# Tensor-engine start-up: warm-up length and the hand-over from weight preparation to the attention pipeline

A Trainium2 kernel in raw Bass, reviewed for correctness before it was run.

## The reference

~~~python
import numpy as np
import jax
import jax.numpy as jnp
def _softmax(x, axis=-1):
    return jax.nn.softmax(x, axis=axis)
def _gelu(x):
    return jax.nn.gelu(x, approximate=True)
def _silu(x):
    return jax.nn.silu(x)
def _sigmoid(x):
    return jax.nn.sigmoid(x)
def _layernorm(x, axis=-1, eps=1e-05):
    m = jnp.mean(x, axis=axis, keepdims=True)
    v = jnp.var(x, axis=axis, keepdims=True)
    return (x - m) / jnp.sqrt(v + eps)
def _scatter_add(tgt, idx, src, axis=0):
    return tgt.at[idx].add(src)
def _segment_sum(src, seg, n):
    return jax.ops.segment_sum(src, seg, n)
kernel_name = 'mk_xattn_ffn_d1_seqx_r4_a3f61a'
def setup_inputs(seed: int=0):
    np.random.seed(seed)
    _w = jnp.asarray
    def _rec_inputs():
        import jax
        import jax.numpy as jnp
        _rk = jax.random.key(seed)
        x = -0.0002928 + 1 * jax.random.normal(jax.random.fold_in(_rk, 1), (2, 1024, 256), jnp.float32)
        _lenS = 1024 - jax.random.randint(jax.random.fold_in(_rk, 7), (2,), 0, max(1, 1024 // 4) + 1, jnp.int32)
        _lenS2 = 64 - jax.random.randint(jax.random.fold_in(_rk, 8), (2,), 0, max(1, 64 // 4) + 1, jnp.int32)
        _ctx_1024P = jax.random.normal(jax.random.fold_in(_rk, 11), (2, 16, 256), jnp.float32)
        _ctx_1024c = jax.random.dirichlet(jax.random.fold_in(_rk, 511), 0.3 * jnp.ones((16,), jnp.float32), (2, 64))
        _ctx_1024t = jnp.einsum('bsk,bkd->bsd', _ctx_1024c, _ctx_1024P)
        _ctx_1024t = _ctx_1024t * jax.lax.rsqrt(jnp.mean(jnp.square(_ctx_1024t)) + 1e-12) * 0.953939
        ctx_1024 = -1.39393e-06 + 0.999914 * (_ctx_1024t + 0.3 * jax.random.normal(jax.random.fold_in(_rk, 611), (2, 64, 256), jnp.float32))
        return (x, ctx_1024)
    x, ctx_1024 = _rec_inputs()
    def _L0_xattn_setup():
        import jax, jax.numpy as jnp
        import numpy as np
        B, S, C = (2, 512, 256)
        H, D = (16, 64)
        key = jax.random.key(seed)
        ks = jax.random.split(key, 8)
        scale_in = 1.0 / np.sqrt(C)
        scale_hd = 1.0 / np.sqrt(H * D)
        return {'inputs_q': jax.random.normal(ks[0], (B, S, C), jnp.float32), 'inputs_kv': jax.random.normal(ks[1], (B, S, C), jnp.float32), 'is_training': 0, 'Wq': jax.random.normal(ks[2], (C, H, D), jnp.float32) * scale_in, 'Wk': jax.random.normal(ks[3], (C, H, D), jnp.float32) * scale_in, 'Wv': jax.random.normal(ks[4], (C, H, D), jnp.float32) * scale_in, 'Wth1': jax.random.normal(ks[5], (H, H), jnp.float32) / np.sqrt(H), 'Wth2': jax.random.normal(ks[6], (H, H), jnp.float32) / np.sqrt(H), 'Wo': jax.random.normal(ks[7], (H, D, C), jnp.float32) * scale_hd}
    _L0_xattn_all = _L0_xattn_setup()
    _L0_xattn_in = {k: v for k, v in _L0_xattn_all.items() if k in ('Wq', 'Wk', 'Wv', 'Wth1', 'Wth2', 'Wo')}
    del _L0_xattn_all
    def _L0_ffn_setup():
        import jax, jax.numpy as jnp
        import numpy as np
        LN_EPS = 1e-05
        def layer_norm(x, g, b):
            mu = jnp.mean(x, axis=-1, keepdims=True)
            var = jnp.var(x, axis=-1, keepdims=True)
            return (x - mu) / jnp.sqrt(var + LN_EPS) * g + b
        def balanced_assignment(scores):
            T, E = scores.shape
            C = T // E
            taken = jnp.zeros((T,), dtype=bool)
            parts = []
            for e in range(E):
                s = jnp.where(taken, -jnp.inf, scores[:, e])
                _, idx = jax.lax.top_k(s, C)
                parts.append(idx)
                taken = taken.at[idx].set(True)
            return jnp.concatenate(parts)
        key = jax.random.key(seed)
        ks = jax.random.split(key, 4)
        B, S, D, F, E = (4, 512, 256, 1024, 8)
        return {'x': jax.random.normal(ks[0], (B, S, D), dtype=jnp.float32), 'centroids': jax.random.normal(ks[1], (E, D), dtype=jnp.float32) * 0.1, 'ln_g': jnp.ones((D,), dtype=jnp.float32), 'ln_b': jnp.zeros((D,), dtype=jnp.float32), 'w1': jax.random.normal(ks[2], (E, D, F), dtype=jnp.float32) * 0.02, 'b1': jnp.zeros((E, F), dtype=jnp.float32), 'w2': jax.random.normal(ks[3], (E, F, D), dtype=jnp.float32) * 0.02, 'b2': jnp.zeros((E, D), dtype=jnp.float32)}
    _L0_ffn_all = _L0_ffn_setup()
    _L0_ffn_in = {k: v for k, v in _L0_ffn_all.items() if k in ('centroids', 'ln_g', 'ln_b', 'w1', 'b1', 'w2', 'b2')}
    del _L0_ffn_all
    return {'x': x, 'ctx_1024': ctx_1024, 'L0_xattn_Wq': _L0_xattn_in['Wq'], 'L0_xattn_Wk': _L0_xattn_in['Wk'], 'L0_xattn_Wv': _L0_xattn_in['Wv'], 'L0_xattn_Wth1': _L0_xattn_in['Wth1'], 'L0_xattn_Wth2': _L0_xattn_in['Wth2'], 'L0_xattn_Wo': _L0_xattn_in['Wo'], 'L0_ffn_centroids': _L0_ffn_in['centroids'], 'L0_ffn_ln_g': _L0_ffn_in['ln_g'], 'L0_ffn_ln_b': _L0_ffn_in['ln_b'], 'L0_ffn_w1': _L0_ffn_in['w1'], 'L0_ffn_b1': _L0_ffn_in['b1'], 'L0_ffn_w2': _L0_ffn_in['w2'], 'L0_ffn_b2': _L0_ffn_in['b2']}
def reference(x, ctx_1024, L0_xattn_Wq, L0_xattn_Wk, L0_xattn_Wv, L0_xattn_Wth1, L0_xattn_Wth2, L0_xattn_Wo, L0_ffn_centroids, L0_ffn_ln_g, L0_ffn_ln_b, L0_ffn_w1, L0_ffn_b1, L0_ffn_w2, L0_ffn_b2):
    import jax
    import jax.numpy as jnp
    def _L0_xattn_ref(inputs_q, inputs_kv, is_training, Wq, Wk, Wv, Wth1, Wth2, Wo):
        import jax, jax.numpy as jnp
        import numpy as np
        B, S, C = (2, 512, 256)
        H, D = (16, 64)
        q = jnp.einsum('bqc,chd->bqhd', inputs_q, Wq) / jnp.sqrt(jnp.asarray(D, inputs_q.dtype))
        k = jnp.einsum('bkc,chd->bkhd', inputs_kv, Wk)
        v = jnp.einsum('bkc,chd->bkhd', inputs_kv, Wv)
        attn = jnp.einsum('bqhd,bkhd->bhqk', q, k)
        attn = jnp.einsum('bhqk,hi->biqk', attn, Wth1)
        attn = jax.nn.softmax(attn, axis=-1)
        attn = jnp.einsum('bhqk,hi->biqk', attn, Wth2)
        out = jnp.einsum('bhqk,bkhd->bqhd', attn, v)
        return jnp.einsum('bqhd,hdc->bqc', out, Wo)
    def _L0_ffn_ref(x, centroids, ln_g, ln_b, w1, b1, w2, b2):
        import jax, jax.numpy as jnp
        import numpy as np
        LN_EPS = 1e-05
        def layer_norm(x, g, b):
            mu = jnp.mean(x, axis=-1, keepdims=True)
            var = jnp.var(x, axis=-1, keepdims=True)
            return (x - mu) / jnp.sqrt(var + LN_EPS) * g + b
        def balanced_assignment(scores):
            T, E = scores.shape
            C = T // E
            taken = jnp.zeros((T,), dtype=bool)
            parts = []
            for e in range(E):
                s = jnp.where(taken, -jnp.inf, scores[:, e])
                _, idx = jax.lax.top_k(s, C)
                parts.append(idx)
                taken = taken.at[idx].set(True)
            return jnp.concatenate(parts)
        D = x.shape[-1]
        feat = x.reshape(-1, D)
        T = feat.shape[0]
        E = centroids.shape[0]
        C = T // E
        norm = layer_norm(feat, ln_g, ln_b)
        scores = jax.lax.stop_gradient(norm @ centroids.T)
        sort_by_expert = balanced_assignment(scores)
        routed = feat[sort_by_expert].reshape(E, C, D)
        h = layer_norm(routed, ln_g, ln_b)
        h = jax.nn.gelu(jnp.einsum('ecd,edf->ecf', h, w1) + b1[:, None, :])
        h = jnp.einsum('ecf,efd->ecd', h, w2) + b2[:, None, :]
        out = routed + h
        inv = jnp.zeros((T,), dtype=jnp.int32).at[sort_by_expert].set(jnp.arange(T, dtype=jnp.int32))
        return out.reshape(T, D)[inv].reshape(x.shape)
    x = x + _L0_xattn_ref(_layernorm(x, axis=-1), ctx_1024, 0, L0_xattn_Wq, L0_xattn_Wk, L0_xattn_Wv, L0_xattn_Wth1, L0_xattn_Wth2, L0_xattn_Wo)
    x = x + _L0_ffn_ref(_layernorm(x, axis=-1), L0_ffn_centroids, L0_ffn_ln_g, L0_ffn_ln_b, L0_ffn_w1, L0_ffn_b1, L0_ffn_w2, L0_ffn_b2)
    return x
_drawn_inputs = setup_inputs
def setup_inputs(seed=0):
    import zlib
    import numpy as np
    out = dict(_drawn_inputs(seed))
    spreads = {'L0_ffn_ln_g': (1.0, 0.2),
     'L0_ffn_ln_b': (0.0, 0.8),
     'L0_ffn_b1': (0.0, 0.466),
     'L0_ffn_b2': (0.0, 0.1)}
    factors = {}
    for name, (base, spread) in spreads.items():
        noise = np.random.default_rng([zlib.crc32(name.encode()), seed]).standard_normal(out[name].shape)
        drawn = base * np.exp(spread * noise) if base else spread * noise
        out[name] = jnp.asarray(drawn.astype(out[name].dtype))
    for name, factor in factors.items():
        out[name] = (out[name] * factor).astype(out[name].dtype)
    return out
~~~

## The kernel before

This version passed the check below.

Parts that the change does not touch are left out, as marked.

~~~python
import concourse.bass as bass
from concourse import mybir
from contextlib import ExitStack
P = 128
B, Q, C = 2, 1024, 256
K, H, D = 64, 16, 64
T = B * Q // P
CC = C // P
HD = H * D
K8 = 8
KG = K // K8
GROUPS = B * KG
COLS = H * K
E, F = 8, 1024
FC = F // P
CAP = B * Q // E
ST = CAP // P
ROUNDS, BITS = 8, 4
TH = 2 ** BITS - 1
DIRECT = 3
BASE = 2.0 ** 23
BASE_BITS = 0x4B000000
LO = 16
EPS = 1e-5
WARM = 18
TAKEN = -3.0e38
C_ID, C_TRI, C_I8, C_IOTA, C_TOK, C_SM, C_EX, C_W, C_END = 0, 128, 256, 264, 280, 312, 328, 456, 584
def build(nc, x, ctxT, wqT, wk, wv, wo, wth1, wth2T, centT, gb, w1, b1, w2, b2, consts, iconsts, out):
    f32, f32r, bf16, i32 = mybir.dt.float32, mybir.dt.float32r, mybir.dt.bfloat16, mybir.dt.int32
    ALU, ACT, AX = mybir.AluOpType, mybir.ActivationFunctionType, mybir.AxisListType
    ds = bass.ds
    rows_dram = nc.dram_tensor("rows_scratch", (B * Q, 2 * C), f32, kind="Internal").ap()
    with ExitStack() as top:
        def sb(name, shape, dt=f32, ctx=top):
            return ctx.enter_context(nc.sbuf_tensor(name, shape, dt))
        def sem(name):
            return top.enter_context(nc.semaphore(name))
        bank = [top.enter_context(nc.psum_tensor(f"bank{i}", [P, 512], f32)) for i in range(8)]
        cst = sb("cst", [P, C_END])
        ics = sb("ics", [P, ROUNDS * TH + 1], i32)
        tri_b = sb("tri_b", [P, P], bf16)
        ones_b = sb("ones_b", [P, 4 * P], bf16)
        cent = sb("cent", [P, CC, E])
        gbs = sb("gbs", [P, 2, CC])
        b1s = sb("b1s", [P, E * FC])
        b2s = sb("b2s", [P, E, C])
        mhalf = sb("mhalf", [P, T])
        ident = cst[:, C_ID:C_ID + P]
        iota = cst[:, C_IOTA:C_IOTA + LO]
        tok = cst[:, C_TOK:C_TOK + 2 * T].rearrange("p (t a) -> p t a", a=2)
        smask = cst[:, C_SM:C_SM + LO]
        expand = cst[0:LO, C_EX:C_EX + P]
        step_w = cst[:, C_W:C_W + ROUNDS * (TH + 1)].rearrange("p (r j) -> p r j", r=ROUNDS)
        xs = sb("xs", [P, T, C])
        Am = sb("Am", [P, 2, B, CC, COLS], f32r)
        Bm = sb("Bm", [P, 2, GROUPS, C], f32r)
        bst = sb("bst", [P, T, 6])
        mv1 = sb("mv1", [P, T, 2])
        r1 = sb("r1", [P, T])
        nmr = sb("nmr", [P, T])
        mxh = sb("mxh", [P, 2, 2, H])
        mx = sb("mx", [P, 2, H])
        sm = sb("sm", [P, 2, H])
        rs = sb("rs", [P, 2, H])
        bst2 = sb("bst2", [P, 2, 6])
        mv2 = sb("mv2", [P, 2, 2])
        sc = sb("sc", [P, 2, 8])
        S = sb("S", [P, E, T])
        M = sb("M", [P, T])
        pen = sb("pen", [P, T])
        Mpre = sb("Mpre", [P, T])
        cmpb = sb("cmpb", [P, TH, T], bf16)
        cntb = sb("cntb", [P, TH + 1], bf16)
        ok = sb("ok", [P, TH + 1])
        acc = sb("acc", [P, 1])
        shi = sb("shi", [P, 1], i32)
        neg = sb("neg", [P, 1], i32)
        bits = sb("bits", [P, 2], i32)
        pre = sb("pre", [P, TH], i32)
        cand = sb("cand", [P, TH], i32)
        GE = sb("GE", [P, 2 * T], bf16)
        INC = sb("INC", [P, 2 * T], bf16)
        one_b = sb("one_b", [P, 2 * T], bf16)
        SEL = sb("SEL", [P, T])
        SLT = sb("SLT", [P, 2 * T])
        slot = sb("slot", [P, T], i32)
        shl = sb("shl", [P, 2, T], i32)
        Loh = sb("Loh", [P, T, LO], bf16)
        Hoh = sb("Hoh", [P, T, LO])
        Htk = sb("Htk", [P, T, 2, LO], bf16)
        Rt = sb("Rt", [LO, 2 * LO])
        Rx = sb("Rx", [P, LO])
        idf = sb("idf", [P, 2, ST])
        idx = sb("idx", [P, 2, ST], i32)
        xn = sb("xn", [P, 2, C])
        xnT = sb("xnT", [P, 2, 2, C], f32r)
        with ExitStack() as prep:
            wrep = sb("wrep", [P, 2, H], f32, prep)
            mix = sb("mix", [P, 2, H, K8], f32, prep)
            ctx_s = sb("ctx_s", [P, CC, B * K], f32, prep)
            wqT_s = sb("wqT_s", [P, HD // P, C], f32, prep)
            wo_s = sb("wo_s", [P, HD // P, C], f32, prep)
            kvT = sb("kvT", [P, 2, HD // P, 2, B * K], f32, prep)
            AB = sb("AB", [P, 2, CC, GROUPS, H, K8], f32, prep)
            with ExitStack() as early:
                wk_s = sb("wk_s", [P, CC, HD], f32, early)
                wv_s = sb("wv_s", [P, CC, HD], f32, early)
            ABT = sb("ABT", [P, 2, GROUPS, C], f32, prep)
        G = sb("G", [P, 2, ST, 2 * C])
        yF = sb("yF", [P, CC, CAP])
        yT = sb("yT", [P, 2, 2, CC, CAP], f32r)
        w1s = sb("w1s", [P, CC, F])
        w2s = sb("w2s", [P, 2, FC, C])
        hT = sb("hT", [P, 2, FC, CAP])
        with ExitStack() as tiles:
            pr = sb("pr", [P, 2, COLS], f32, tiles)
            pT = sb("pT", [P, 2, 2, COLS], f32r, tiles)
            x1 = sb("x1", [P, 2, C], f32, tiles)
            row = sb("row", [P, 2, 2 * C], f32, tiles)
            yTs = sb("yTs", [P, 2, C], f32, tiles)
        w1p = sb("w1p", [P, 2, 2, CC, F], f32r)
        s_in = {n: sem("in_" + n) for n in ("cst", "ctx", "wk", "wv", "wq", "wo", "rep", "small", "x")}
        s_consts, s_ones, s_zero, s_mix = sem("consts_made"), sem("ones_made"), sem("zeros_made"), sem("mix_made")
        s_fill, s_evA, s_evD = sem("bank_filled"), sem("filled_copied_act"), sem("filled_copied_dve")
        s_bn1, s_mv1, s_ve1, s_r1 = sem("x_stats"), sem("x_mean_var"), sem("x_var_eps"), sem("x_rstd")
        s_nmr, s_xn, s_xT = sem("x_minus_mean_rstd"), sem("xn_made"), sem("xn_transposed")
        s_xTh, s_xTs = sem("xnT_high"), sem("xnT_rest")
        s_lg, s_mx, s_sub, s_exp = sem("logits_made"), sem("max_made"), sem("max_subtracted"), sem("exp_made")
        s_sum, s_rc, s_pn = sem("sum_made"), sem("recip_made"), sem("probs_made")
        s_pT, s_pTh, s_pTs = sem("probs_transposed"), sem("probsT_high"), sem("probsT_rest")
        s_pv, s_x1, s_bn2, s_mv2 = sem("attn_made"), sem("x1_made"), sem("x1_stats"), sem("x1_mean_var")
        s_ln, s_yn, s_res = sem("ln_steps"), sem("yn_made"), sem("residual_made")
        s_row = [sem("row_stored_even"), sem("row_stored_odd")]
        s_yT, s_yTs, s_scp, s_sc = sem("yn_transposed"), sem("ynT_copied"), sem("scores_in_psum"), sem("scores_made")
        r_m, r_cmp, r_cnt, r_tot = sem("masked_scores"), sem("compared"), sem("counted"), sem("totals_made")
        r_j, r_int, r_neg, r_bits, r_pre, r_cand = (sem("r_" + n) for n in ("sum", "sum_int", "neg", "bits", "kept_bits", "cand"))
        r_ge, r_inc, r_rank, r_sel = sem("r_ge"), sem("r_inc"), sem("r_rank"), sem("r_sel")
        r_slt, r_slot, r_hl, r_pen1, r_pen, r_mpre = (sem("r_" + n) for n in ("slt", "slot", "hl", "pen1", "pen", "mpre"))
        r_loh, r_hoh, r_htk = sem("r_loh"), sem("r_hoh"), sem("r_htk")
        r_R, r_Rt, r_Rx, r_Rxm = sem("r_R"), sem("r_Rt"), sem("r_Rx"), sem("r_Rxm")
        r_idf, r_idx = sem("r_idf"), sem("r_idx")
        e_w1, e_w1h, e_w1l = sem("w1_loaded"), sem("w1_high"), sem("w1_rest")
        e_w2 = [sem("w2_even"), sem("w2_odd")]
        e_g = [sem(f"gathered{i}") for i in range(4)]
        e_gT, e_yT, e_yl, e_h, e_hs = sem("rows_transposed"), sem("rowsT_copied"), sem("rowsT_rest"), sem("hidden_in_psum"), sem("hidden_made")
        e_o, e_rb, e_fin = sem("expert_out"), sem("residual_bias"), sem("rows_final")
        e_out = [sem(f"rows_scattered{i}") for i in range(4)]
        block = top.enter_context(nc.Block())
        def wait(eng, s, val):
            if isinstance(val, int) and val <= 0:
                return
            eng.wait_ge(s, val)
        def wait_alone(eng, s, val):
            wait(eng, s, val)
            if not isinstance(val, int):
                eng.nop(nofuse=True)
        def steps(eng, first, loop_from, loop_to, last, step):
            for i in range(first, loop_from):
                step(i, i % 2)
            with eng.Fori(loop_from, loop_to - 1, 2) as i:
                step(i, loop_from % 2)
                step(i + 1, 1 - loop_from % 2)
            for i in range(loop_to, last):
                step(i, i % 2)
        def live(t, n=T):
            return not isinstance(t, int) or 0 <= t < n
        def searches(k):
            return live(k, E - 1)
        def par(t, u, lag):
            return (u - lag) % 2
        A_FIRST, A_LOOP, A_LOOP_END, A_LAST = -2, 7, 13, T + 7
        R_FIRST, R_LOOP, R_LOOP_END, R_LAST = 0, 3, 7, E + 2
        MIXED, LATE, FILLS = 36, 46, 52
        def late(s):
            return {0: range(LATE, LATE + 3), 1: range(LATE + 3, FILLS)}.get(s, ()) if isinstance(s, int) else ()
        def fill_bank(f):
            return bank[f % 8 if f < LATE else 4 + (f - LATE) % 3]
        def wait_copied(eng, f):
            if f < MIXED:
                wait(eng, s_evA, f // 2 + 1)
                wait(eng, s_evD, (f + 1) // 2)
            else:
                wait(eng, s_evD, MIXED // 2 + f - MIXED + 1)
        def copy_fill(f, copy):
            src = bank[f % 8]
# ... lines 186 to 206 left out
        def _(sp):
# ... lines 208 to 232 left out
            def load_w(k, u):
                wait(sp, e_w1l, CC * k)
                sp.dma_start(w1s[:], w1[ds(k, 1)].rearrange("e (c p) f -> p (e c) f", p=P)).then_inc(e_w1, 16)
                if not isinstance(k, int) or k > 1:
                    wait(sp, e_o, ST * (k - 1))
                    sp.dma_start(w2s[:, u], w2[ds(k, 1)].rearrange("e (c p) f -> p (e c) f", p=P)).then_inc(e_w2[u], 16)
# ... lines 239 to 342 left out
        def _(act):
# ... lines 344 to 346 left out
            def mixed_high(f):
                act.wait_ge(s_fill, f + 1)
                nc.scalar.activation(mixed(f, 0), fill_bank(f)[:], ACT.Copy).then_inc(s_evA, 1)
            for f in range(LATE):
                if f == MIXED:
                    act.wait_ge(s_nmr, 1)
# ... lines 353 to 360 left out
            def attn(s, u):
# ... lines 362 to 379 left out
                t = s + 2
                if live(t) and not (isinstance(s, int) and s < 0):
                    wait(act, s_xT, t - 1)
                    normalize(t, par(t, u, -2))
# ... lines 384 to 445 left out
        def _(dve):
            nc.vector.memset(ones_b[:], 1.0).then_inc(s_ones, 1)
            def mixed_rest(f):
                dve.wait_ge(s_evA, MIXED // 2 + f - MIXED + 1)
                nc.vector.tensor_tensor(mixed(f, 1), fill_bank(f)[:], mixed(f, 0).bitcast(f32), ALU.subtract).then_inc(s_evD, 1)
            for f in range(LATE):
                if f >= MIXED:
                    mixed_rest(f)
# ... lines 454 to 582 left out
            def narrow(k, r, v):
                between = r == 2 and live(k - 1, E)
                n = ROUNDS * k + r
                a, b = (r + 1) % 2, r % 2
# ... lines 587 to 598 left out
                    nc.vector.tensor_scalar(neg[:], ok[:, TH // 2:TH // 2 + 1], 0.0, -1.0, ALU.is_ge, ALU.mult).then_inc(r_neg, 1)
                    wait(dve, r_neg, k + 1)
                if between:
                    indices(k - 1, v, 1)
                if r < DIRECT:
                    wait(dve, r_int, DIRECT * k + r + 1)
                if r == 0:
                    nc.vector.tensor_scalar(cand[:], ics[:, TH:2 * TH], neg[:], new,
                                            ALU.bitwise_xor, ALU.bitwise_xor).then_inc(r_cand, 1)
                    nc.vector.tensor_tensor(bits[:, b:b + 1], new, neg[:], ALU.bitwise_xor).then_inc(r_bits, 1)
                else:
                    wait(dve, r_pre, (ROUNDS - 1) * k + r)
                    if r < ROUNDS - 1:
                        nc.vector.tensor_scalar(cand[:], pre[:], new, None, ALU.bitwise_xor).then_inc(r_cand, 1)
                        nc.vector.tensor_tensor(bits[:, b:b + 1], bits[:, a:a + 1], new, ALU.bitwise_xor).then_inc(r_bits, 1)
                    else:
                        nc.vector.tensor_tensor(bits[:, b:b + 1], pre[:, 0:1], new, ALU.bitwise_xor).then_inc(r_bits, 1)
                if between:
                    indices(k - 1, v, 2)
            def select(k):
                if searches(k):
                    th = bits[:, (ROUNDS - 1) % 2:(ROUNDS - 1) % 2 + 1].bitcast(f32)
                    wait(dve, r_bits, ROUNDS * (k + 1))
                    nc.vector.tensor_scalar(GE[:, 0:T], M[:], th, None, ALU.is_gt).then_inc(r_ge, 1)
                    nc.vector.tensor_scalar(GE[:, T:], M[:], th, None, ALU.is_equal).then_inc(r_ge, 1)
                else:
                    wait(dve, r_pen, k)
                    wait(dve, r_rank, k)
                    nc.vector.tensor_scalar(GE[:, 0:T], pen[:], 0.0, None, ALU.is_equal).then_inc(r_ge, 1)
                    nc.vector.tensor_scalar(GE[:, T:], pen[:], 0.0, None, ALU.is_gt).then_inc(r_ge, 1)
                wait(dve, r_ge, 2 * k + 2)
                nc.vector.tensor_tensor_scan(INC[:], one_b[:], GE[:], 0.0, ALU.mult, ALU.add).then_inc(r_inc, 1)
                wait(dve, r_pen, k)
                nc.vector.scalar_tensor_tensor(pen[:], GE[:, 0:T], TAKEN, pen[:], ALU.mult, ALU.add).then_inc(r_pen1, 1)
                wait(dve, r_pen1, k + 1)
                if live(k + 1, E):
                    nc.vector.tensor_tensor(Mpre[:], S[:, ds(k + 1, 1), :].rearrange("p e t -> p (e t)"), pen[:],
                                            ALU.add).then_inc(r_mpre, 1)
                rank = bank[6][:, 32:32 + 2 * T]
                wait(dve, r_rank, k + 1)
                nc.vector.scalar_tensor_tensor(SEL[:], rank[:, T:], float(CAP), GE[:, T:], ALU.is_lt, ALU.mult).then_inc(r_sel, 1)
                nc.vector.scalar_tensor_tensor(SLT[:, 0:T], rank[:, 0:T], 1.0, GE[:, 0:T], ALU.add, ALU.mult).then_inc(r_slt, 1)
                wait(dve, r_sel, k + 1)
                if live(k + 1, E):
                    wait(dve, r_mpre, k + 1)
                    nc.vector.scalar_tensor_tensor(M[:], SEL[:], TAKEN, Mpre[:], ALU.mult, ALU.add).then_inc(r_m, 1)
                nc.vector.scalar_tensor_tensor(SLT[:, T:], rank[:, T:], 1.0, SEL[:], ALU.add, ALU.mult).then_inc(r_slt, 1)
            def slots(k):
                wait(dve, r_slt, 2 * k + 2)
                nc.vector.scalar_tensor_tensor(slot[:], SLT[:, 0:T], -1.0, SLT[:, T:], ALU.add, ALU.add).then_inc(r_slot, 1)
                nc.vector.scalar_tensor_tensor(pen[:], SEL[:], TAKEN, pen[:], ALU.mult, ALU.add).then_inc(r_pen, 1)
            def halves(k):
                wait(dve, r_slot, k + 1)
                nc.vector.tensor_scalar(shl[:, 1, :], slot[:], 4, None, ALU.arith_shift_right).then_inc(r_hl, 1)
                nc.vector.tensor_scalar(shl[:, 0, :], slot[:], 15, None, ALU.bitwise_and).then_inc(r_hl, 1)
            def one_hot(k, half, to, s):
                wait(dve, r_R, k)
                wait(dve, r_hl, 2 * k + 2)
                nc.vector.tensor_tensor(to[:], iota.unsqueeze(1).to_broadcast([P, T, LO]),
                                        shl[:, half, :].unsqueeze(2).to_broadcast([P, T, LO]), ALU.is_equal).then_inc(s, 1)
            def indices(k, v, part):
                if part == 0:
                    wait(dve, r_Rx, k + 1)
                    nc.vector.tensor_tensor(Rx[:], bank[7][:, 32:32 + LO], smask, ALU.mult).then_inc(r_Rxm, 1)
                if part == 1:
                    wait(dve, r_Rxm, k + 1)
                    nc.vector.tensor_reduce(idf[:, v, :], Rx[:].rearrange("p (a b) -> p a b", a=ST), AX.X, ALU.add).then_inc(r_idf, 1)
                if part == 2:
                    for a in range(ST):
                        wait(dve, e_out[2 * v + a], 16 * (k // 2))
                    wait(dve, r_idf, k + 1)
                    nc.vector.tensor_copy(idx[:, v, :], idf[:, v, :]).then_inc(r_idx, 1)
            def final(e, v, a):
                wait(dve, e_o, ST * e + a + 1)
                wait(dve, e_rb, ST * e + a + 1)
                nc.vector.tensor_tensor(G[:, v, a, C:], bank[4 + a][:, 0:C], G[:, v, a, C:], ALU.add).then_inc(e_fin, 1)
            def experts(k, u):
                for r in range(ROUNDS):
                    if searches(k):
                        compare(k, r)
                        keep(k, r)
                    if r == 0 and live(k - 1, E):
                        slots(k - 1)
                    if searches(k):
                        count(k, r)
                    if r == 0 and live(k - 1, E):
                        halves(k - 1)
                        one_hot(k - 1, 1, Hoh, r_hoh)
                        one_hot(k - 1, 0, Loh, r_loh)
                    if r == 0 and live(k, E) and not searches(k):
                        select(k)
                    if r == 2 and live(k - 1, E) and not searches(k):
                        for part in range(3):
                            indices(k - 1, 1 - u, part)
                    if r in (4, 7) and live(k - 2, E):
                        final(k - 2, u, r // 7)
                    if searches(k):
                        narrow(k, r, 1 - u)
                if searches(k):
                    select(k)
            steps(dve, R_FIRST, R_LOOP, R_LOOP_END, R_LAST, experts)
        @block.tensor
        def _(pe):
            def mm(out_, l, r, start, stop):
                return nc.tensor.matmul(out_, l, r, start=start, stop=stop)
            def mm3(out_, l, r, start, stop):
                mm(out_, l(0), r(0), start, False)
                mm(out_, l(0), r(1), False, False)
                return mm(out_, l(1), r(0), False, stop)
            pe.wait_ge(s_ones, 1)
            for _ in range(WARM):
                mm(bank[7][:], ones_b[:, 0:P], ones_b[:], True, True)
            pe.wait_ge(s_in["ctx"], 16)
            f = 0
            for w, name in ((wk_s, "wk"), (wv_s, "wv")):
                pe.wait_ge(s_in[name], 16)
                for g in range(2):
                    for j in range(4):
                        for c in range(CC):
                            last = mm(bank[f][:, j * P:(j + 1) * P], w[:, c, (4 * g + j) * P:(4 * g + j + 1) * P],
                                      ctx_s[:, c, :], c == 0, c == CC - 1)
                    last.then_inc(s_fill, 1)
                    f += 1
            pe.wait_ge(s_zero, 2)
            for side, (w, name) in enumerate(((wqT_s, "wq"), (wo_s, "wo"))):
                pe.wait_ge(s_in[name], 16)
                wait_copied(pe, 1 + 2 * side)
                for c in range(CC):
                    if f >= 8:
                        wait_copied(pe, f - 5)
                    for m in range(HD // P):
                        last = mm(bank[(f + m // 2) % 8][:, m % 2 * 2 * P:(m % 2 + 1) * 2 * P],
                                  w[:, m, c * P:(c + 1) * P], kvT[:, side, m].rearrange("p o n -> p (o n)"), True, True)
                    last.then_inc(s_fill, 4)
                    f += 4
            pe.wait_ge(s_in["cst"], 16)
            for side in range(2):
                for g in range(8):
                    wait_copied(pe, max(f - 8, 11 + 8 * side))
                    for h in range(2):
                        for c in range(CC):
                            last = nc.tensor.transpose(bank[f % 8][:, h * C + c * P:h * C + (c + 1) * P],
                                                       AB[:, side, c, 2 * g + h, :, :].rearrange("p h k -> p (h k)"), ident)
                    last.then_inc(s_fill, 1)
                    f += 1
            pe.wait_ge(s_mix, 3)
            def mixed_fill(f):
                side, g = (f - MIXED) // 8, (f - MIXED) % 8
                wait_copied(pe, max(f - (8 if f < LATE else 3), 27 + 8 * side))
                mix_s = mix[:, side].rearrange("p h k -> p (h k)")
                if side == 0:
                    for j in range(4):
                        k, c = g // 4 * KG + g % 2 * 4 + j, g % 4 // 2
                        last = mm(fill_bank(f)[:, j * P:(j + 1) * P], ABT[:, 0, k, c * P:(c + 1) * P], mix_s, True, True)
                else:
                    for j in range(2):
                        last = mm(fill_bank(f)[:, j * C:(j + 1) * C], mix_s, ABT[:, 1, 2 * g + j, :], True, True)
                last.then_inc(s_fill, 1)
            for f in range(MIXED, LATE):
                mixed_fill(f)
            wait_copied(pe, LATE - 1)
            pe.wait_ge(s_in["small"], 80)
            pe.wait_ge(s_in["small"], 80)
            def attn(s, u):
                t = s + 1
                if live(t):
                    v = par(t, u, -1)
                    wait(pe, s_xn, t + 1)
                    wait(pe, s_xTs, t)
                    wait(pe, s_yTs, 2 * (s - 5))
                    for c in range(CC):
                        last = nc.tensor.transpose(bank[7][:, c * P:(c + 1) * P], xn[:, v, c * P:(c + 1) * P], ident)
                    last.then_inc(s_xT, 1)
                t = s - 2
                if live(t):
                    v = par(t, u, 2)
                    if isinstance(t, int) and t == 0:
                        wait_copied(pe, FILLS - 1)
                    wait(pe, s_pn, t + 1)
                    for g in range(2):
                        wait(pe, s_pTs, 2 * (t - 1) + g + 1)
                        for j in range(4):
                            q = (4 * g + j) * P
                            last = nc.tensor.transpose(bank[4 + g][:, j * P:(j + 1) * P], pr[:, v, q:q + P], ident)
                        last.then_inc(s_pT, 1)
                t = s
                if live(t):
                    v = par(t, u, 0)
                    wait(pe, s_xTs, t + 1)
                    wait(pe, s_sub, 2 * (t - 1))
                    for g in range(2):
                        for c in range(CC):
                            last = mm3(bank[2 * v + g][:], lambda i: xnT[:, i, v, c * P:(c + 1) * P],
                                       lambda i: Am[:, i, ds(t // (T // B), 1), c, g * 512:(g + 1) * 512].rearrange(
                                           "p b n -> p (b n)"), c == 0, c == CC - 1)
                    last.then_inc(s_lg, 1)
                for f in late(s):
                    mixed_fill(f)
                t = s - 5
                if live(t):
                    v = par(t, u, 5)
                    wait(pe, s_yn, t + 1)
                    if live(s + 1):
                        wait(pe, s_xTs, s + 2)
                    else:
                        wait(pe, s_yTs, 2 * t)
                    for c in range(CC):
                        last = nc.tensor.transpose(bank[7][:, c * P:(c + 1) * P], row[:, v, c * P:(c + 1) * P], ident)
                    last.then_inc(s_yT, 1)
                t = s - 6
                if live(t):
                    v = par(t, u, 6)
                    wait(pe, s_yTs, 2 * t + 2)
                    wait(pe, s_x1, min(s - 2, T) if isinstance(s, int) else s - 2)
                    wait(pe, s_sc, t)
                    for c in range(CC):
                        last = mm(bank[6][:, C:C + E], yTs[:, v, c * P:(c + 1) * P], cent[:, c, :], c == 0, c == CC - 1)
                    last.then_inc(s_scp, 1)
                t = s - 2
                if live(t):
                    v = par(t, u, 2)
                    wait(pe, s_x1, t)
                    for g in range(KG):
                        wait(pe, s_pTs, 2 * t + g // 4 + 1)
                        last = mm3(bank[6][:, 0:C], lambda i: pT[:, i, v, g * P:(g + 1) * P],
                                   lambda i: Bm[:, i, ds(t // (T // B) * KG + g, 1), :].rearrange("p g c -> p (g c)"),
                                   g == 0, g == KG - 1)
                    last.then_inc(s_pv, 1)
            steps(pe, A_FIRST, A_LOOP, A_LOOP_END, A_LAST, attn)
            pe.wait_ge(s_sc, T)
            def total(k, r):
                wait(pe, r_cnt, ROUNDS * k + r + 1)
                wait(pe, r_j, ROUNDS * k + r)
                if r == 0:
                    wait(pe, r_slt, 2 * k)
                mm(bank[6][:, 0:TH + 1], ones_b[:, 0:P], cntb[:], True, True).then_inc(r_tot, 1)
            def ranks(k):
                wait(pe, r_ge, 2 * k + 2)
                wait(pe, r_j, ROUNDS * (k + 1 if searches(k) else k))
                wait(pe, r_slt, 2 * k)
                mm(bank[6][:, 32:32 + 2 * T], tri_b[:], GE[:], True, False)
                wait(pe, r_inc, k + 1)
                mm(bank[6][:, 32:32 + 2 * T], ones_b[:, 0:P], INC[:], False, True).then_inc(r_rank, 1)
            def tokens(k):
                wait(pe, r_htk, k + 1)
                wait(pe, r_loh, k + 1)
                wait(pe, r_Rxm, k)
                for t in range(T):
                    last = mm(bank[7][0:LO, 0:2 * LO], Loh[:, t, :], Htk[:, t].rearrange("p a h -> p (a h)"), t == 0, t == T - 1)
                last.then_inc(r_R, 1)
            def spread(k):
                wait(pe, r_Rt, k + 1)
                mm(bank[7][:, 32:32 + LO], expand, Rt[:, 0:LO], True, False)
                mm(bank[7][:, 32:32 + LO], expand, Rt[:, LO:], False, True).then_inc(r_Rx, 1)
            def rows(e, v, h):
                wait(pe, e_yT, 4 * e)
                for a in range(ST):
                    wait(pe, e_g[2 * v + a], 16 * h)
                    for c in range(CC):
                        last = nc.tensor.transpose(bank[0][:, c * CAP + a * P:c * CAP + (a + 1) * P],
                                                   G[:, v, a, c * P:(c + 1) * P], ident)
                last.then_inc(e_gT, 1)
            def up(e, v, f):
                if f == 0:
                    wait(pe, e_w1l, CC * (e + 1))
                g, q = f // 2, f % 2
                if q == 0:
                    if g == 3:
                        wait(pe, e_hs, FC * e + 2)
                    else:
                        wait(pe, e_hs, FC * (e - 1) + (8 if g == 0 else 2 * g + 2))
                for c in range(CC):
                    if f == 0:
                        wait(pe, e_yl, CC * e + c + 1)
                    last = mm3(bank[1 + g % 3][:, q * CAP:(q + 1) * CAP], lambda i: w1p[:, i, v, c, f * P:(f + 1) * P],
                               lambda i: yT[:, i, v, c, :], c == 0, c == CC - 1)
                if q == 1:
                    last.then_inc(e_h, 1)
            def down(e, v, n, h):
                a, f = n // FC, n % FC
                if n == 0:
                    wait(pe, e_w2[v], 16 * h)
                    wait(pe, e_fin, ST * (e - 1) + 1)
                if n == FC:
                    wait(pe, e_fin, ST * e)
                if a == 0:
                    wait(pe, e_hs, FC * e + f + 1)
                last = mm(bank[4 + a][:, 0:C], hT[:, v, f, a * P:(a + 1) * P], w2s[:, v, f, :], f == 0, f == FC - 1)
                if f == FC - 1:
                    last.then_inc(e_o, 1)
            UP_TAIL, UP_HEAD = {0: (4, 6), 1: (6, 8)}, {7: (0, 2)}
            DOWN = {0: (0, 2), 2: (2, 5), 3: (5, 8), 4: (8, 11), 5: (11, 11), 6: (13, 16)}
            def experts(k, u):
                if live(k - 2, E):
                    for f in range(2, 4):
                        up(k - 2, u, f)
                for r in range(ROUNDS):
                    if searches(k):
                        total(k, r)
                    if r == 1 and live(k - 1, E) and not live(k - 2, E):
                        spread(k - 1)
                    if live(k - 2, E):
                        for f in range(*UP_TAIL.get(r, (0, 0))):
                            up(k - 2, u, f)
                            if f == 6 and live(k - 1, E):
                                spread(k - 1)
                        for n in range(*DOWN.get(r, (0, 0))):
                            down(k - 2, u, n, k // 2)
                    if r == 5 and live(k - 1, E):
                        rows(k - 1, 1 - u, (k + 1) // 2)
                    if r == 5 and live(k - 2, E):
                        for n in range(DOWN[5][1], DOWN[6][0]):
                            down(k - 2, u, n, k // 2)
                    if r == 0 and live(k - 1, E):
                        tokens(k - 1)
                    if r == 0 and live(k, E) and not searches(k):
                        ranks(k)
                    if live(k - 1, E):
                        for f in range(*UP_HEAD.get(r, (0, 0))):
                            up(k - 1, 1 - u, f)
                if searches(k):
                    ranks(k)
            steps(pe, R_FIRST, R_LOOP, R_LOOP_END, R_LAST, experts)
_NAMES = ["x", "ctxT", "wqT", "wk", "wv", "wo", "wth1", "wth2T", "centT", "gb", "w1", "b1", "w2", "b2", "consts", "iconsts"]
def kernel(**inputs):
    import numpy as np
    import concourse.bacc as bacc
    from concourse import mybir as mb
    from concourse.bass_utils import run_bass_kernel_spmd as run
    a = {k: np.asarray(v) for k, v in inputs.items()}
    g, b = a["L0_ffn_ln_g"], a["L0_ffn_ln_b"]
    consts = np.zeros((P, C_END), np.float32)
    p = np.arange(P)
    consts[:, C_ID:C_ID + P] = p[:, None] == p
    consts[:, C_TRI:C_TRI + P] = (p[:, None] < p) - 1.0
    consts[:, C_I8:C_I8 + K8] = p[:, None] % K8 == np.arange(K8)
    consts[:, C_IOTA:C_IOTA + LO] = np.arange(LO)
    consts[:, C_TOK:C_TOK + 2 * T:2] = np.arange(T) * P
    consts[:, C_TOK + 1:C_TOK + 2 * T:2] = p[:, None]
    consts[:, C_SM:C_SM + LO] = np.arange(LO) % 8 == p[:, None] // LO
    for r in range(ROUNDS):
        w = consts[:, C_W + r * (TH + 1):C_W + (r + 1) * (TH + 1)]
        w[:, :TH] = 2.0 ** (32 - BITS * (r + 1))
        w[:, TH] = BASE if r >= DIRECT else 0.0
    consts[:, C_W + 7] *= -7.0
    consts[:LO, C_EX:C_EX + P] = np.arange(LO)[:, None] == p % LO
    ic = np.zeros((ROUNDS, TH), np.int64)
    for r in range(ROUNDS):
        ic[r] = np.arange(1, TH + 1) << (32 - BITS * (r + 1))
        if r > DIRECT and (r - DIRECT) % 2:
            ic[r] ^= BASE_BITS
    ic[0] = np.where(ic[0] >= 2 ** 31, ic[0] ^ 2 ** 31, ic[0] ^ (2 ** 32 - 1))
# ... lines 951 to 972 left out
    args = [nc.dram_tensor(n + "_dram", arrays[n + "_dram"].shape, mb.dt.from_np(arrays[n + "_dram"].dtype),
                           kind="ExternalInput").ap() for n in _NAMES]
    out = nc.dram_tensor("out_dram", (B * Q, C), mb.dt.float32, kind="ExternalOutput").ap()
# ... lines 976 to 979 left out
~~~

## The change

The change shortens the stretch in which the tensor engine does no useful work before the attention tiles start. The warm-up drops from 18 dummy matmuls to 12. The wait for the copies of the first 46 bank fills moves from ahead of the attention pipeline to just before the first logits, the first consumer of the mixed weights. The transpose of the first normalized x tile can then run while the scalar and vector engines are still copying the last mixed fills.

~~~diff
--- before.py
+++ after.py
@@ -21,9 +21,9 @@
 BASE = 2.0 ** 23
 BASE_BITS = 0x4B000000
 LO = 16
 EPS = 1e-5
-WARM = 18
+WARM = 12
 TAKEN = -3.0e38
 C_ID, C_TRI, C_I8, C_IOTA, C_TOK, C_SM, C_EX, C_W, C_END = 0, 128, 256, 264, 280, 312, 328, 456, 584
 def build(nc, x, ctxT, wqT, wk, wv, wo, wth1, wth2T, centT, gb, w1, b1, w2, b2, consts, iconsts, out):
     f32, f32r, bf16, i32 = mybir.dt.float32, mybir.dt.float32r, mybir.dt.bfloat16, mybir.dt.int32
@@ -755,9 +755,8 @@
                         last = mm(fill_bank(f)[:, j * C:(j + 1) * C], mix_s, ABT[:, 1, 2 * g + j, :], True, True)
                 last.then_inc(s_fill, 1)
             for f in range(MIXED, LATE):
                 mixed_fill(f)
-            wait_copied(pe, LATE - 1)
             pe.wait_ge(s_in["small"], 80)
             pe.wait_ge(s_in["small"], 80)
             def attn(s, u):
                 t = s + 1
@@ -783,8 +782,10 @@
                         last.then_inc(s_pT, 1)
                 t = s
                 if live(t):
                     v = par(t, u, 0)
+                    if isinstance(t, int) and t == 0:
+                        wait_copied(pe, LATE - 1)
                     wait(pe, s_xTs, t + 1)
                     wait(pe, s_sub, 2 * (t - 1))
                     for g in range(2):
                         for c in range(CC):
~~~

## The check

The check is the build for the chip, then a run in the instruction-level simulator with its race detector on. The run must end, and the outputs must be finite and agree with the reference within bounds. The ways it can end:

A. it passes
B. a data race: two accesses to the same memory (SBUF, PSUM or DRAM) that nothing orders, a PSUM bank conflict among them
C. a semaphore race: a wait that different increments can meet, or an increment or clear that is not ordered with a wait and can change what the wait sees
D. deadlock or hang: instructions wait on each other for ever, whether the build finds the cycle, the simulator stops, or the run times out
E. NaN or inf turns up in an output or on the way
F. wrong values: finite, but they differ from the reference by more than the check allows
G. a read of memory that was never written or still holds another tile's data, or an access out of bounds
H. the build refuses the kernel: no space, an operand or instruction that the hardware rules do not allow, or a check of the builder such as low-precision accumulation
I. the chip stops the program with an error

## The review, before the run

**What the old wait covered.** `wait_copied(pe, LATE - 1)` stood between `mixed_fill(45)` and all of `attn`. It requires `s_evD >= 18 + 45 - 36 + 1 = 28`, which is 18 odd plain copies plus 10 `mixed_rest` copies. It therefore protected every bank that fills 36..45 had left unread, as well as the logits.

**Banks of fills 36..45.** `fill_bank(f)` is `bank[f % 8]` below LATE, so the banks are 4, 5, 6, 7, 0, 1, 2, 3, 4, 5. Fill 39 is the last user of bank 7. Its readers are ACT `mixed_high(39)` and then DVE `mixed_rest(39)`, which reads `fill_bank(f)[:]`, the whole bank.

**First PE work in `attn` now.**
- `A_FIRST` is -2, and s = -2 does nothing.
- At s = -1, t = s + 1 = 0 is live, and PE transposes `xn` into `bank[7][:, c * P:(c + 1) * P]`, columns 0..255.
- Its waits are `wait(pe, s_xn, 1)`, `wait(pe, s_xTs, 0)` and `wait(pe, s_yTs, -12)`. The last two are dropped by `val <= 0`.

**Does anything else order that write after the reads of fill 39?**
- Fill 44 waits for copy 36. Fill 45 waits for copy `max(45 - 8, 35) = 37`, that is `s_evD >= 20`. The copy of fill 39 is `s_evD = 22`, two increments later.
- `s_xn` comes from the normalization of tile 0, whose lines are partly left out. ACT waits for `s_nmr` at `f == MIXED`, which suggests it normalizes there, before `mixed_high(36)`.
- Even if ACT normalized after its whole fill loop, `s_xn` would cover only ACT. ACT reaches fill 45 on `s_fill`, which carries no more DVE progress than `s_evD >= 20`, so `mixed_rest(39)` stays unordered.
- `s_in["small"]` counts input loads, and no visible line ties it to the copies.

Nothing shown orders the transpose after DVE's read of bank 7.

**Timing.** When fill 45 is released, DVE has finished rest 37 and still owes 38 and 39, each a 512-column PSUM pass. PE has only two matmuls of fill 45 before the transposes. An overlap on bank 7 is plausible in time as well as in the ordering. The Trainium skill's "PSUM — Partial Sum Buffer" says such accesses to one bank and quadrant are not arbitrated, so only semaphores can separate them. If the transpose lands first, `mixed_rest(39)` subtracts from x data and one piece of `Am`'s low part is wrong.

**The moved wait.** At s = 0 it precedes the logits, which write banks 0..3 (fills 40..43) and read `Am` (fills 36..43). That use is safe. It comes too late for bank 7 at s = -1; a `wait_copied(pe, 39)` would be needed there.

**Late fills.** `mixed_fill(46)` goes to bank 4, last filled by 44, while its own wait names only copy 43. The moved wait covers 45 and precedes `late(0)` in the same step, so this is safe. Fill 47 in bank 5 (last fill 45) and fill 48 in bank 6 (last fill 38) are covered too.

**Banks 4 and 5 for the probability transposes.** `wait_copied(pe, FILLS - 1)` at t = 0 is unchanged.

**Second x transpose.** At s = 0 it waits for `s_xTs >= 1`, which follows the first transpose's consumers, so it is ordered.

**Deadlock.** All 46 early fills are still issued before `attn`, and the visible ACT and DVE fill loops need only those fills and `s_nmr`. The count 28 is reachable, and no cycle appears.

**Semaphore use.** No increment or clear moved. `s_evD` is raised only by DVE in order, so each count has one meaning.

**WARM.** The dummy matmuls write bank 7, nobody reads the result, and PE's own order puts fill 7 after them. No count depends on 18.

**Build, shapes, numerics.** No operand, dtype or allocation changed. The `isinstance(t, int)` guard suits s = 0, which is in the unrolled part because `A_LOOP` is 7.

The least trusted place is the s = -1 transpose into bank 7 against `mixed_rest(39)`, and perhaps `mixed_high(39)`.

A 6%, B 87%, C 1%, D 1%, E 1%, F 2%, G 1%, H 0.5%, I 0.5%.

Forecast: B

## The result

The version failed with a data race.

~~~text
PsumBankConflict: PSUM bank conflict (core 0): PE WRITE(bank7) and the earlier DVE READ(bank7) both use PSUM bank 7, partitions 0-31, and nothing orders them: the earlier instruction is DVE instruction #62 and engine PE is only synchronized with DVE instructions through #60. Two engines may not access one 2048-byte PSUM bank within the same 32-partition quadrant at the same time, reads included and whether or not their bytes overlap (here partitions 0-127 on DVE and 0-127 on PE): the bank is one single-ported RAM per partition and the hardware does not arbitrate. On trn2 the NEFF runs to completion and NRT reports TRAINIUM_NC_ERROR_TYPE_PSUM_COLLISION (NRT_EXEC_COMPLETED_WITH_ERR, code 1004), a colliding read can return corrupted data and a colliding Activation or DVE write is mostly dropped; measured for every pairing of a PE write, an Activation read or write and a DVE read or write in one block, clean across quadrants and across banks. Order the two with a semaphore wait, or put them on different banks. (neuron-cc's scheduler fences such pairs, in a pass concourse does not run; Tile serializes the accesses to each PSUM bank.)
Prior Instruction I-1617 : DVE TensorTensor wait:S[filled_copied_act]>=22 out=[dt.float32r@Am_set+5632:[[8192, 128], [1, 512]]] in=[dt.float32@bank7_set:[[512, 128], [1, 512]], dt.float32@Am_set+1536:[[8192, 128], [1, 512]]] op=AluOpType.subtract  update:S[filled_copied_dve]++1
Current Instruction I-3259 :  PE Matmult wait:S[xn_made]>=1 out=[dt.float32@bank7_set:[[512, 128], [1, 128]]] in=[dt.float32@cst_set:[[584, 128], [1, 128]], dt.float32@xn_set:[[512, 128], [1, 128]]] start_tensor_calc=True stop_tensor_calc=True is_transpose=True tile_size=(128, 128) tile_position=(0, 0) 
~~~

## The repair

A later version passed the same check. Against the failing version:

~~~diff
--- before.py
+++ after.py
@@ -752,18 +752,19 @@
                         last = mm(fill_bank(f)[:, j * P:(j + 1) * P], ABT[:, 0, k, c * P:(c + 1) * P], mix_s, True, True)
                 else:
                     for j in range(2):
                         last = mm(fill_bank(f)[:, j * C:(j + 1) * C], mix_s, ABT[:, 1, 2 * g + j, :], True, True)
                 last.then_inc(s_fill, 1)
             for f in range(MIXED, LATE):
                 mixed_fill(f)
             pe.wait_ge(s_in["small"], 80)
             pe.wait_ge(s_in["small"], 80)
+            wait_copied(pe, MIXED + 3)
             def attn(s, u):
                 t = s + 1
                 if live(t):
                     v = par(t, u, -1)
                     wait(pe, s_xn, t + 1)
                     wait(pe, s_xTs, t)
                     wait(pe, s_yTs, 2 * (s - 5))
                     for c in range(CC):
                         last = nc.tensor.transpose(bank[7][:, c * P:(c + 1) * P], xn[:, v, c * P:(c + 1) * P], ident)
~~~

## Why

**The pair in the message.** The earlier access is a DVE subtract that waits for `filled_copied_act >= 22` and reads the whole of bank 7. In `mixed_rest(f)` the wait is `MIXED // 2 + f - MIXED + 1`, so 18 + f - 36 + 1 = 22 gives f = 39. Since `fill_bank(39)` is `bank[39 % 8]`, the bank is 7, as reported.

The later access is a PE transpose. It waits for `xn_made >= 1`, reads `xn` and the identity in `cst`, and writes 128 columns of bank 7. That is the first block of `nc.tensor.transpose(bank[7][:, c * P:(c + 1) * P], xn[:, v, c * P:(c + 1) * P], ident)` at s = -1, where t = s + 1 = 0 is the first live stage.

**What ordered them before.** `wait_copied(pe, LATE - 1)` stood ahead of all attention steps. It requires `s_evD >= 18 + 45 - 36 + 1 = 28`. The copy of fill 39 brings `s_evD` to 22, so the wait covered it.

**What is left after the move.**
- At s = -1 the transpose has three waits. Those on `s_xTs` and `s_yTs` have values 0 and -12 and are dropped. The one on `s_xn` belongs to the normalization of x, not to the copies.
- PE's last wait on the copies is the one in `mixed_fill(45)`: `max(45 - 8, 35) = 37`, so `s_evD >= 20`.
- DVE may still owe the copies of fills 38 and 39. The message agrees: PE is synchronized with DVE through #60 and the conflicting read is #62, two later.
- The moved wait runs at s = 0, after the s = -1 transpose has been issued.

The old wait had two jobs. It made the mixed weights ready for the logits, and it freed the banks that the early steps write. The move kept the first job and dropped the second for bank 7.

**The repair.** The added line is `wait_copied(pe, MIXED + 3)`, ahead of `attn`. MIXED + 3 is 39, so it waits for `s_evD >= 18 + 39 - 36 + 1 = 22`, exactly the increment carried by the conflicting read. The transpose can then start only after that read completes.

It covers the scalar engine too. `mixed_rest(39)` itself waits for `s_evA >= 22`, which counts 18 plain copies and the four `mixed_high` of fills 36 to 39. So ACT's read of bank 7 is also finished.

This cures the fault rather than silencing the check, because it adds the missing order on the semaphore raised by the reader. It also keeps part of the overlap sought: PE waits for 22 copies where the old line asked for 28.

**What has nothing to do with it.** `WARM = 12` stays in the version that passed. The wait at s = 0 stays too: it still guards the logits in banks 0 to 3 and their reads of `Am`, and the fault lay in leaving nothing in its old place for bank 7. The repeated `pe.wait_ge(s_in["small"], 80)` concerns input loads and is the same in all versions.

**What is not settled.** The report names one pair only. Whether `mixed_high(39)` on ACT was also unordered depends on where tile 0 is normalized, and those lines are left out. No run shows whether the two accesses overlapped in time, or what values the failing version gave.

## On a chip

It would do harm on a chip if the two accesses overlap in time: the tool message says the hardware does not arbitrate, the run ends with code 1004 and the colliding read can return corrupted data, and the Trainium skill's "PSUM — Partial Sum Buffer" reports the same as measured. Even without a same-cycle collision, a transpose that lands first puts x data under `mixed_rest(39)`, so a piece of the low part of `Am` comes out wrong; this follows from the code. How often the overlap would occur on silicon is not shown.

## The review in hindsight

The review forecast B and named the pair that the tool reported: the s = -1 transpose into bank 7 against `mixed_rest(39)`. The deciding step was to turn the waits into counts: "Fill 45 waits for copy `max(45 - 8, 35) = 37`, that is `s_evD >= 20`. The copy of fill 39 is `s_evD = 22`, two increments later." The message shows the same gap of two, #60 against #62.

It also weighed a way out that the left-out lines might have held. It argued that even a late `s_xn` would carry no more DVE progress than `s_evD >= 20`, so by the printed waits a later normalization of tile 0 on ACT would not have changed the conclusion.

The wait it proposed, `wait_copied(pe, 39)`, is the repair's `wait_copied(pe, MIXED + 3)`. Its added "perhaps `mixed_high(39)`" remains open, since the report names only the DVE read. No real flaw is visible.

## What to carry to other kernels

Before a wait is moved towards the consumer it seems to serve, list everything it ordered: the data it made ready and also the banks or buffers it showed to be free. For each PSUM bank that the newly exposed code touches, find the last accesses to it, reads and writes, on every other engine, and compare the count each one brings its semaphore to with the highest count of that semaphore already waited for. Do this at the first trips of a pipeline in particular, where waits with values of zero or less are dropped. A wait on the input operand does not by itself show that the output bank is free.
